# A change to a kernel

A Trainium2 kernel in raw Bass. Each change is traced through the code before it is run; then its result is given, and at the end why.

## The inputs

The reference program's inputs, by name, type and shape:

~~~text
L0_attn_hidden_states: float32 [4, 512, 128]
L0_attn_Wq: float32 [128, 128]
L0_attn_bq: float32 [128]
L0_attn_Wk: float32 [128, 128]
L0_attn_bk: float32 [128]
L0_attn_Wv: float32 [128, 128]
L0_attn_bv: float32 [128]
L0_attn_Wo: float32 [128, 128]
L0_attn_bo: float32 [128]
L0_attn_rel_emb: float32 [257, 8]
L0_attn_M: float32 [16, 8, 8]
L0_attn_z: float32 [16, 8]
L0_attn_gate_alpha: float32 []
L0_ffn_gate_w: float32 [128, 8]
L0_ffn_ew1: float32 [8, 128, 256]
L0_ffn_ew2: float32 [8, 128, 256]
L0_ffn_ew3: float32 [8, 256, 128]
L0_ffn_sw1: float32 [128, 256]
L0_ffn_sw2: float32 [128, 256]
L0_ffn_sw3: float32 [256, 128]
L1_attn_Wq_amp: float32 [128, 128]
L1_attn_Wk_amp: float32 [128, 128]
L1_attn_Wq_phi: float32 [128, 128]
L1_attn_Wk_phi: float32 [128, 128]
L1_attn_Wv: float32 [128, 128]
L1_attn_Wo: float32 [128, 128]
L1_attn_score_log_scale: float32 [16]
L1_ffn_gate_w: float32 [8, 128]
L1_ffn_w1: float32 [8, 128, 128]
L1_ffn_b1: float32 [8, 128]
L1_ffn_w2: float32 [8, 128, 128]
L1_ffn_b2: float32 [8, 128]
L1_ffn_w3: float32 [8, 128, 128]
L1_ffn_b3: float32 [8, 128]
L1_ffn_sw1: float32 [256, 128]
L1_ffn_sw2: float32 [256, 128]
L1_ffn_sw3: float32 [128, 256]
~~~

## The kernel

This version passes the check below. Parts that the changes do not touch are left out, as marked.

~~~python
from contextlib import ExitStack
from math import log, pi, sqrt
import numpy as np
import concourse.bass as bass
from concourse import mybir
F32 = mybir.dt.float32
BF16 = mybir.dt.bfloat16
ALU = mybir.AluOpType
ACT = mybir.ActivationFunctionType
AX = mybir.AxisListType
P = 128
B, S, D = 4, 512, 128
H, HD = 16, 8
T = S // P
E = 8
F0 = 256
HID = 128
REL = 128
NQ = 32
UQ = 64
NU = S // UQ
G2 = UQ // NQ
SLOTS = 6
ROWS = 2 * SLOTS * HD
Q_RUNS = ((0, 3), (3, 2), (5, 1))
K_RUNS = ((0, 3, 0), (3, 2, 1), (5, 1, 2))
RING = 14
TILE = H * UQ
NEG = -1e30
LN_EPS = 1e-5
B_H, B_U, B_O, B_PV, B_MISC, B_S = 0, 1, 2, 3, 4, 5
NSB = 3
COLS_A = [("WqT", D), ("WkT", D), ("WvT", D), ("gate0", E), ("MZ", D + H), ("ident", P), ("idx", E),
          ("bq", 1), ("bk", 1), ("e_near", 1), ("e_far", 1), ("alpha", 1), ("sls", 1), ("halfpi", 1),
          ("b1", E), ("b2", E), ("b3", E), ("mean8", P), ("maskn", P), ("maskt", P), ("bo", D), ("bv", D),
          ("WoT", D), ("sw1", F0), ("sw2", F0), ("sw3", 2 * D)]
COLS_B = [("ew1", E * F0), ("ew2", E * F0), ("ew3", E * 2 * D)]
COLS_C = [("Wqa", D), ("Wka", D), ("Wqp", D), ("Wkp", D), ("Wv1", D), ("WoT1", D), ("gate1", E),
          ("tw1", E * HID), ("tw2", E * D), ("tw3", E * HID), ("tsw1", F0), ("tsw2", F0), ("tsw3", 2 * D)]
def offsets(cols):
    at, out = 0, {}
    for name, n in cols:
        out[name] = (at, n)
        at += n
    return out, at
OFF_A, NA = offsets(COLS_A)
OFF_B, NB = offsets(COLS_B)
OFF_C, NC = offsets(COLS_C)
SLOTS0 = NU * T
AT_MAX, AT_SUB, AT_PV, AT_EVAC = 4, 8, 9, 12
AT_NATURAL, AT_BACK, AT_OUT = 17, 18, 19
NSLOT0 = (NU - 2) * T + AT_OUT + 1
FFN_BEFORE = 14
FFN_AT = {33: 14, 35: 15, 37: 16, 39: 17}
def program(nc, x, wa, wb, wc, etab, out):
    ctx = ExitStack()
    with ctx:
        def sb(name, shape, dt=F32):
            return ctx.enter_context(nc.sbuf_tensor(name, shape, dt))
        def sem(name):
            s = ctx.enter_context(nc.semaphore(name))
            return s
        per_batch = []
        def bsem(name):
            s = sem(name)
            per_batch.append(s)
            return s
        WA = sb("WA", [P, NA])
        WB = sb("WB", [P, NB])
        WC = sb("WC", [P, NC])
        def w(name, a=0, n=None):
            for off, t in ((OFF_A, WA), (OFF_B, WB), (OFF_C, WC)):
                if name in off:
                    at, width = off[name]
                    return t[:, at + a:at + a + (width if n is None else n)]
        ET = sb("ET", [ROWS, 4 * P], BF16)
        QBD = sb("QBD", [ROWS, H // 2, 2, S], BF16)
        KS = sb("KS", [P, 2, H // 2, S], BF16)
        QR = sb("QR", [P, H, S], BF16)
        KL = KS[:, :, :, :].rearrange("p a b s -> p (a b) s")
        QL = QR
        VP = sb("VP", [P, T, H, 32])
        RG = sb("RG", [P, RING * TILE])
        MB = sb("MB", [P, 2, TILE])
        X = sb("X", [P, T, D])
        XN = sb("XN", [P, T, D])
        XT = sb("XT", [P, S])
        G = sb("G", [P, T, D])
        TH = sb("TH", [P, S])
        AA = sb("AA", [P, S])
        HH = sb("HH", [P, 2, 2, S])
        ACC = sb("ACC", [P, T, D])
        SS = sb("SS", [P, T, D])
        R1 = sb("R1", [P, T, H * G2])
        M1 = sb("M1", [P, H * T])
        M2 = sb("M2", [H * G2, NQ])
        NM = sb("NM", [H * T, P])
        NR = sb("NR", [H * T, P])
        NMP = sb("NMP", [H * T, 3, P], BF16)
        CTX = sb("CTX", [P, 2, P])
        RDN = sb("RDN", [P, 4 * H])
        CN = sb("CN", [P, D])
        CT = sb("CT", [P, P])
        GBV = sb("GBV", [P, D])
        IDB = sb("IDB", [P, P], BF16)
        MKN = sb("MKN", [P, P], BF16)
        MKT = sb("MKT", [P, P], BF16)
# ... lines 108 to 116 left out
        WMK = sb("WMK", [P, T, 2 * E])
        WT = SS[0:2 * E, :, :].rearrange("p t d -> p (t d)")
        hb1 = sb("hb1", [P, E])
        def region(at, n, dt=F32):
            v = RG[:, at:at + n]
            return v if dt is F32 else v.bitcast(dt)
        F3 = region(0, 3 * S).rearrange("p (a s) -> p a s", a=3)
        R3 = region(3 * S, 3 * S).rearrange("p (a s) -> p a s", a=3)
        PARTS = region(6 * S, 9 * S // 2, BF16).rearrange("p (a c s) -> p a c s", a=3, c=3)
        QEO = region(11 * S, 3 * S, BF16).rearrange("p (a c s) -> p a c s", a=2, c=3)
        QMIN, QEX, SG, QMAX = (region((14 + i) * S, S) for i in range(4))
# ... lines 128 to 131 left out
        PCOL = (0, 512, 896, 1152)
        PH = 1280
        PL = region(0, 2 * 4 * PH).rearrange("p (b j n) -> p b j n", b=2, j=4)
        CT1 = region(20 * S, 2 * S).rearrange("p (a s) -> p a s", a=2)
        CN1 = region(22 * S, S).rearrange("p (t d) -> p t d", t=T)
        CTT = region(23 * S, S)
        XS = region(26 * S, 2 * S).rearrange("p (a s) -> p a s", a=2)
        YT = G[:, :, :].rearrange("p t d -> p (t d)")
        C3 = HH[:, 0, 0, :]
        HE = HH[:, 0, 1, :]
        CC = HH[:, 1, :, :]
        MBE = MB[:, :, :].rearrange("p b (a s) -> p b a s", a=2)
        PS = ctx.enter_context(nc.psum_tensor("PS", [P, 8, 512], F32))
        def bank(i, n=512, a=0):
            return PS[:, i, a:a + n]
        d_q = nc.dram_tensor("d_q", [3, HD, H, S], BF16).ap()
        d_k = nc.dram_tensor("d_k", [2, SLOTS, HD, H, S], BF16).ap()
        d_e = nc.dram_tensor("d_e", [6, HD, H, S], BF16).ap()
        d_m = nc.dram_tensor("d_m", [2, H * G2, NQ], F32).ap()
        d_c = nc.dram_tensor("d_c", [2, 3, 2, HD, H, S], BF16).ap()
        d_n = nc.dram_tensor("d_n", [3, H * T, P], BF16).ap()
        d_w = nc.dram_tensor("d_w", [2 * E, S], F32).ap()
        d_t = nc.dram_tensor("d_t", [3, 2 * HD, 4 * P], BF16).ap()
        s_wa, s_wb, s_wc, s_et, s_etd, s_etl = (sem(n) for n in ("wa_in", "wb_in", "wc_in", "etab_in", "etab_out", "etab_set"))
        s_pre_pool, s_pre_dve, s_gexp, s_etp = (sem(n) for n in ("pool_set", "dve_set", "gate_exp", "etab_parts"))
        s_arrived, s_cleared = sem("sequence_ended"), sem("semaphores_cleared")
        chain_dve, chain_act, chain_pool = sem("dve_step"), sem("act_step"), sem("pool_step")
        x_in, var_ready, rstd_ready, xn_ready, xt_ps, xt_ready = (bsem(n) for n in ("x_in", "var", "rstd", "xn", "xt_psum", "xt"))
        proj_q, proj_k, proj_v, logit_ps, qk_sb, v_set, logits_read = (
            bsem(n) for n in ("q_psum", "k_psum", "v_psum", "logits_psum", "qk_sbuf", "v_set", "logits_read"))
        qeo_zero, parts_ready, qeo_ready, dq_out, de_out, qk_in, rel_in = (
            bsem(n) for n in ("qeo_zero", "parts", "qeo", "parts_in_dram", "qeo_in_dram", "qk_stacked", "qrel_stacked"))
        qmin_ready, qexp_ready, sg_ready, glob_ps, g_ready = (bsem(n) for n in ("qmin", "qexp", "sigma", "global_psum", "global"))
        rdm_ready, rexp_ready = bsem("route_diff"), bsem("route_exp")
        hu_ps, th_ready, hh_ready, fo_ps, fo_used = (bsem(n) for n in ("hu_psum", "tanh", "hh", "ffn_psum", "ffn_added"))
        sc_ps, sc_copied, red_done, m1_ready, mt_ps, m2_ready = (
            bsem(n) for n in ("scores_psum", "scores_copied", "maxed", "max_of_keys", "max_transposed", "max_rows"))
        dm_out, mb_in0, mb_in1, sub_dve, sub_pool, p_ready, pv_done = (
            bsem(n) for n in ("max_in_dram", "max_spread_even", "max_spread_odd", "shifted_dve", "shifted_pool", "probs", "pv"))
        mb_in = (mb_in0, mb_in1)
        ctx_ready, nat_ps, cn_ready, back_ps, ct_ready, at_ps, ss_ready = (
            bsem(n) for n in ("ctx", "ctx_natural", "ctx_normed", "ctx_back_psum", "ctx_back", "attn_psum", "attn"))
        rest2_ready = bsem("rests_of_q_k")
        qmax_ready, kf_ready, hi_ready, rest_ready, mid_ready, kparts_ready, gn_ready, s_x0 = (
            bsem(n) for n in ("qmax", "k_far", "hi_parts", "rests", "mid_parts", "k_far_parts", "global_scaled", "x0"))
        ga_ready, x1_ready = bsem("gelu_tanh0"), bsem("x1")
        var1, rstd1, xn1, xt_ps1, xt1 = (bsem(n) for n in ("var1", "rstd1", "xn1", "xt_psum1", "xt1"))
        amp_ps, phi_ps, v_ps1, lg_ps1, z_sb, tp_sb, v_set1, lg_read1 = (
            bsem(n) for n in ("amp_psum", "phi_psum", "v_psum1", "logits_psum1", "amp_sbuf", "phase", "v_set1", "logits_read1"))
        nab_r, ex_r, u_r, ln_r, amp_r, sq_r, msq_ps, rt_r, abs_r, cos_r, parts1, dc_out, l1_in = (
            bsem(n) for n in ("neg_abs", "exp_abs", "one_plus", "ln", "amp", "amp_sq", "meansq_psum", "rms", "phase_abs",
                              "cos_sin", "parts1", "parts1_in_dram", "stacked1"))
        lge_r, lgx_r, wm_r, wt_ps, wt_r, dw_out, wb_in0, wb_in1, xs_r = (
            bsem(n) for n in ("l1_route_diff", "l1_route_exp", "weights1", "weights_psum", "weights_t", "weights_in_dram",
                              "expert_spread_even", "expert_spread_odd", "xs"))
        wb_in = (wb_in0, wb_in1)
        hu1_ps, th1_r, h1_r, fo1_ps, y_c, y_add, yt_ps, yn_r = (
            bsem(n) for n in ("hu1_psum", "tanh1", "hh1", "ffn1_psum", "expert_term", "y_added", "y_psum", "y_used"))
        s1_ps, s1_max, nmt_ps, nm_r, dn_out, nm_in = (
            bsem(n) for n in ("s1_psum", "s1_maxed", "max1_transposed", "neg_max", "neg_max_in_dram", "neg_max_in"))
        s2_ps, p1_r, pv1, ctx1, nat1_ps, cn1, back1_ps, ctt_r, at1_ps, ga1, xo_r, out_done = (
            bsem(n) for n in ("s2_psum", "probs1", "pv1", "ctx1", "ctx1_natural", "ctx1_normed", "ctx1_back_psum",
                              "ctx1_back", "attn1_psum", "gelu_tanh1", "x_out", "out_written"))
        cs_r = bsem("cos_sin_scaled")
        abz_r, hi1_r, rest1_r, mid1_r = (bsem(n) for n in ("amp_abs", "hi_parts1", "rests1", "mid_parts1"))
        groups = {}
        names = ("sync", "gpsimd", "tensor", "vector", "scalar")
        for i, s in enumerate(per_batch):
            groups.setdefault(names[i % 5], []).append(s)
        def end_sequence(eng, name, b, own=None):
            eng.sem_inc(s_arrived, 1)
            eng.wait_ge(s_arrived, (b + 1) * 5)
            eng.nop(nofuse=True)
            for s in groups[name] + ([own] if own is not None else []):
                eng.sem_clear(s)
            eng.sem_inc(s_cleared, 1)
            eng.wait_ge(s_cleared, (b + 1) * 5)
            eng.nop(nofuse=True)
        block = ctx.enter_context(nc.Block())
        @block.sync
        def _(sp):
            sp.dma_start(WA[:, :], wa).then_inc(s_wa, 16)
            sp.dma_start(TH[0:2 * HD, :], etab).then_inc(s_et, 16)
            sp.dma_start(WB[:, :], wb).then_inc(s_wb, 16)
# ... lines 216 to 219 left out
            for two in range(2):
                for first, n, part in K_RUNS:
                    for j in range(n):
                        r = two * SLOTS * HD + (first + j) * HD
                        sp.dma_start(ET[r:r + HD, :], d_t[part, two * HD:(two + 1) * HD, :]).then_inc(s_etl, 16)
            sp.dma_start(WC[:, :], wc).then_inc(s_wc, 16)
            with sp.Fori(0, B) as b:
# ... lines 227 to 235 left out
                for two in range(2):
                    for first, n in Q_RUNS:
                        r = two * SLOTS * HD + first * HD
                        sp.dma_start(QBD[r:r + n * HD, :, two, :],
                                     d_q[0:n].rearrange("c d (a t) s -> t (c d) a s", t=2)[two]).then_inc(qk_in, 16)
                    r = two * SLOTS * HD
                    for t in range(2):
                        sp.dma_start(KS[r:r + SLOTS * HD, t, :, :],
                                     d_k[t].rearrange("c d (a t) s -> t (c d) a s", t=2)[two]).then_inc(qk_in, 16)
                sp.wait_ge(qeo_ready, 1)
                sp.dma_start(d_e.rearrange("c d h s -> (d h) c s"), QEO.rearrange("p a c s -> p (a c) s")).then_inc(de_out, 16)
                sp.wait_ge(de_out, 16)
                for two in range(2):
                    for first, n in Q_RUNS:
                        r = two * SLOTS * HD + first * HD
                        sp.dma_start(QR[r:r + n * HD, :, :],
                                     d_e[3 * two:3 * two + n].rearrange("c d h s -> (c d) h s")).then_inc(rel_in, 16)
                for u in range(NU):
# ... lines 254 to 264 left out
                def spread(e):
                    if e >= 2:
                        sp.wait_ge(y_c, e - 1)
                        sp.wait_ge(xs_r, e - 1)
                    for a in range(2):
                        sp.dma_start(MBE[:, e % 2, a, :], d_w[a * E + e:a * E + e + 1, :].to_broadcast([P, S])
                                     ).then_inc(wb_in[e % 2], 16)
# ... lines 272 to 279 left out
                for first, n in Q_RUNS:
                    sp.dma_start(QL[2 * first * HD:2 * (first + n) * HD, :, :],
                                 d_c[0, 0:n].rearrange("c u d h s -> (c u d) h s")).then_inc(l1_in, 16)
                for first, n, part in K_RUNS:
                    r = 2 * first * HD
                    sp.dma_start(KL[r:r + 2 * n * HD, :, :],
                                 d_c[1, part:part + 1].rearrange("c u d h s -> c (u d) (h s)")
                                 .to_broadcast([n, 2 * HD, H * S])).then_inc(l1_in, 16)
                for e in range(2, E - 1):
                    spread(e)
                sp.wait_ge(nm_r, 1)
                sp.dma_start(d_n.rearrange("c r n -> r c n"), NMP[:, :, :]).then_inc(dn_out, 16)
                sp.wait_ge(dn_out, 16)
                sp.dma_start(QL[ROWS:ROWS + 3, :, :], d_n.rearrange("c (h t) n -> c h (t n)", h=H)).then_inc(nm_in, 16)
                spread(E - 1)
                sp.wait_ge(xo_r, 1)
                sp.dma_start(out[bass.ds(b * S, S), :].rearrange("(t p) d -> p t d", p=P), X[:, :, :]).then_inc(out_done, 16)
                sp.wait_ge(out_done, 16)
                end_sequence(sp, "sync", b)
        @block.gpsimd
        def _(pool):
            nc.gpsimd.memset(QBD[:, :, :, :], 0.0).then_inc(s_pre_pool, 1)
            nc.gpsimd.memset(VP[:, :, :, :], 0.0).then_inc(s_pre_pool, 1)
            nc.gpsimd.memset(half[:, :], -0.5).then_inc(s_pre_pool, 1)
            pool.wait_ge(s_pre_pool, 3)
            v2 = VP[:, :, :, :].rearrange("p t (a two) c -> p (t a) two c", two=2)
            for two in range(2):
                nc.gpsimd.memset(v2[:, :, two, 16 + 8 * two:24 + 8 * two], 1.0).then_inc(s_pre_pool, 1)
            pool.wait_ge(s_pre_pool, 5)
            with pool.Fori(0, B) as b:
                nc.gpsimd.memset(QEO.rearrange("p a c s -> p (a c s)").bitcast(F32), 0.0).then_inc(qeo_zero, 1)
                pool.wait_ge(var_ready, 1)
                nc.gpsimd.tensor_tensor(rs[:, :], ve[:, :], half[:, :], ALU.pow).then_inc(rstd_ready, 1)
                pool.wait_ge(qk_sb, 2)
                nc.gpsimd.tensor_scalar(QMIN, F3[:, 0, :], 0.0, None, ALU.min).then_inc(qmin_ready, 1)
                nc.gpsimd.tensor_scalar(F3[:, 2, 0:S // 2], F3[:, 1, 0:S // 2], w("e_near"), None, ALU.add).then_inc(kf_ready, 1)
                nc.gpsimd.tensor_scalar(F3[:, 2, S // 2:S], F3[:, 1, S // 2:S], w("e_far"), None, ALU.add).then_inc(kf_ready, 1)
                pool.wait_ge(hi_ready, 3)
                nc.gpsimd.tensor_tensor(R3[:, 2, :], F3[:, 2, :], PARTS[:, 2, 0, :], ALU.subtract).then_inc(rest_ready, 1)
                pool.wait_ge(mid_ready, 2)
                nc.gpsimd.tensor_tensor(PARTS[:, 2, 2, :], R3[:, 2, :], PARTS[:, 2, 1, :], ALU.subtract).then_inc(kparts_ready, 1)
                nc.gpsimd.tensor_scalar(QMAX, F3[:, 0, :], 0.0, None, ALU.max).then_inc(qmax_ready, 1)
                pool.wait_ge(qexp_ready, 1)
                pool.wait_ge(qmax_ready, 1)
                nc.gpsimd.tensor_tensor(SG, QMAX, QEX, ALU.add).then_inc(sg_ready, 1)
                pool.wait_ge(gn_ready, 1)
                nc.gpsimd.tensor_tensor(G[:, :, :], G[:, :, :], GBV[:, None, :].to_broadcast([P, T, D]), ALU.add).then_inc(g_ready, 1)
                for u in range(NU):
                    pool.wait_ge(mb_in[u % 2], 16 * (u // 2 + 1))
                    for kb in range(1, T):
                        tile = region((T * u + kb) % RING * TILE, TILE)
                        pool.wait_ge(red_done, T * u + kb + 1)
                        nc.gpsimd.tensor_tensor(tile, tile, MB[:, u % 2, :], ALU.subtract).then_inc(sub_pool, 1)
                pool.wait_ge(var1, 1)
                nc.gpsimd.tensor_tensor(rs[:, :], ve[:, :], half[:, :], ALU.pow).then_inc(rstd1, 1)
                pool.wait_ge(xt1, 1)
                def weighted(e):
                    pool.wait_ge(wb_in[e % 2], 32 * (e // 2 + 1))
                    if e == 0:
                        pool.wait_ge(dc_out, 16)
                    if e >= 2:
                        pool.wait_ge(hu1_ps, 2 + e - 1)
                    nc.gpsimd.tensor_tensor(XS[:, e % 2, :], XT[:, :], MBE[:, e % 2, 0, :], ALU.mult).then_inc(xs_r, 1)
                def added(e):
                    pool.wait_ge(y_c, e + 1)
                    if e:
                        pool.wait_ge(y_add, e)
                    nc.gpsimd.tensor_tensor(YT[:, :], YT[:, :], CC[:, e % 2, :], ALU.add).then_inc(y_add, 1)
                weighted(0)
                weighted(1)
                for e in range(E):
                    added(e)
                    if e + 2 < E:
                        weighted(e + 2)
                end_sequence(pool, "gpsimd", b)
        @block.tensor
        def _(pe):
            mm = nc.tensor.matmul
            pe.wait_ge(s_wa, 16)
            pe.wait_ge(s_pre_pool, 5)
            pe.wait_ge(s_pre_dve, 1)
            def transpose_tiles(done):
                for t in range(T):
                    last = nc.tensor.transpose(bank(B_MISC, P, t * P), XN[:, t, :], w("ident"))
                last.then_inc(done, 1)
            def ffn_step(s):
                e, fi = s // 2, s % 2
                a, c = (w("sw1", fi * P, P), w("sw2", fi * P, P)) if e == 0 else (
                    w("ew1", (e - 1) * F0 + fi * P, P), w("ew2", (e - 1) * F0 + fi * P, P))
                if s:
                    pe.wait_ge(hh_ready, s)
                mm(bank(B_H), a, XT[:, :], start=True, stop=True)
                mm(bank(B_U), c, XT[:, :], start=True, stop=True).then_inc(hu_ps, 1)
            def ffn_out(e):
                pe.wait_ge(hh_ready, 2 * e + 2)
                if e:
                    pe.wait_ge(fo_used, e)
                else:
                    pe.wait_ge(v_set, 1)
                for t in range(T):
                    for fi in range(2):
                        a = w("sw3", fi * D, D) if e == 0 else w("ew3", ((e - 1) * 2 + fi) * D, D)
                        last = mm(bank(B_O, P, t * P), HH[:, e % 2, fi, t * P:(t + 1) * P], a, start=fi == 0, stop=fi == 1)
                last.then_inc(fo_ps, 1)
            def ffn_one(s):
                ffn_step(s)
                if s >= 2 and s % 2 == 0:
                    ffn_out(s // 2 - 1)
            def score_tile(i):
                u, kb = i // T, i % T
                far = abs(u * UQ // P - kb) >= 2
                for g in range(G2):
                    n = G2 * i + g
                    ps = bank(B_S + n % NSB)
                    q0 = u * UQ + g * NQ
                    if n >= NSB:
                        pe.wait_ge(sc_copied, n - NSB + 1)
                    for a in range(H // 2):
                        last = mm(ps[:, a * 2 * NQ:(a + 1) * 2 * NQ], KS[0:ROWS, int(far), a, kb * P:(kb + 1) * P],
                                  QBD[:, a, :, q0:q0 + NQ], start=a == 0, stop=far and a == H // 2 - 1,
                                  skip_group_check=True)
                    if not far:
                        v = ps.rearrange("p (h q) -> p h q", h=H)
                        for j in range(NQ // 2):
                            at = kb * P - (q0 + 2 * j) + 2 * P
                            last = mm(v[:, :, 2 * j:2 * j + 2], ET[:, at:at + P], QR[0:ROWS, :, q0 + 2 * j:q0 + 2 * j + 2],
                                      start=False, stop=j == NQ // 2 - 1, skip_group_check=True)
                    last.then_inc(sc_ps, 1)
            def max_transpose(v):
                pe.wait_ge(m1_ready, v + 1)
                if v >= 4 and v % 2 == 0:
                    pe.wait_ge(ss_ready, (v - 4) // 2 + 1)
                elif v:
                    pe.wait_ge(m2_ready, v)
                nc.tensor.transpose(PS[0:H * G2, B_MISC, 0:P], M1[:, 0:H * G2], w("ident")).then_inc(mt_ps, 1)
            def pv(v, kb):
                pe.wait_ge(p_ready, T * v + kb + 1)
                if kb == 0:
                    if v:
                        pe.wait_ge(ctx_ready, v)
                    else:
                        pe.wait_ge(logits_read, 1)
                tile = region((T * v + kb) % RING * TILE, TILE).rearrange("p (h q) -> p h q", h=H)
                for half_ in range(2):
                    for two in range(2):
                        for j in range(4):
                            h = half_ * 8 + 2 * j + two
                            last = mm(PS[32 * j:32 * j + 32, B_PV, half_ * UQ:(half_ + 1) * UQ], VP[:, kb, h, :], tile[:, h, :],
                                      start=kb == 0 and half_ == 0 and two == 0, stop=kb == T - 1, skip_group_check=True)
                last.then_inc(pv_done, 1)
            def natural(c):
                pe.wait_ge(ctx_ready, 2 * c + 2)
                if c < T - 1:
                    pe.wait_ge(m2_ready, 2 * c + 4)
                else:
                    pe.wait_ge(ss_ready, c)
                for a in range(2):
                    last = nc.tensor.transpose(bank(B_MISC, P, a * P), CTX[:, a, :], w("ident"))
                last.then_inc(nat_ps, 1)
            def back(c):
                pe.wait_ge(cn_ready, c + 1)
                nc.tensor.transpose(bank(B_MISC, P), CN[:, :], w("ident")).then_inc(back_ps, 1)
            def attn_out(c):
                pe.wait_ge(ct_ready, c + 1)
                mm(bank(B_MISC, P), CT[:, :], w("WoT"), start=True, stop=True).then_inc(at_ps, 1)
            def ffn1_shared(s):
                pe.wait_ge(s_wc, 16)
                if s:
                    pe.wait_ge(h1_r, s)
                else:
                    pe.wait_ge(z_sb, 1)
                mm(bank(B_H), w("tsw1", s * P, P), XT[:, :], start=True, stop=True)
                mm(bank(B_U), w("tsw2", s * P, P), XT[:, :], start=True, stop=True).then_inc(hu1_ps, 1)
            def ffn1_shared_out():
                pe.wait_ge(h1_r, 2)
                pe.wait_ge(v_set1, 1)
                mm(bank(B_O), w("tsw3", 0, D), HH[:, 0, 0, :], start=True, stop=False)
                mm(bank(B_O), w("tsw3", D, D), HH[:, 0, 1, :], start=False, stop=True).then_inc(fo1_ps, 1)
            def expert1_in(e):
                pe.wait_ge(xs_r, e + 1)
                pe.wait_ge(h1_r, 2 + 2 * e)
                mm(bank(B_H), w("tw1", e * HID, HID), XS[:, e % 2, :], start=True, stop=True)
                mm(bank(B_U), w("tw3", e * HID, HID), XS[:, e % 2, :], start=True, stop=True).then_inc(hu1_ps, 1)
            def expert1_out(e):
                pe.wait_ge(h1_r, 2 + 2 * e + 2)
                pe.wait_ge(y_c, e) if e else pe.wait_ge(yn_r, 1)
                mm(bank(B_O), w("tw2", e * D, D), HE, start=True, stop=True).then_inc(fo1_ps, 1)
            def s1_bank(n, tile, heads):
                if n >= NSB:
                    pe.wait_ge(s1_max, n - NSB + 1)
                width = (tile + 1) * P
                ps = bank(B_S + n % NSB)
                for a, h in enumerate(heads):
                    o = ps[:, a * width:(a + 1) * width]
                    mm(o, QL[0:ROWS, h, tile * P:(tile + 1) * P], KL[0:ROWS, h, 0:width], start=a == 0, stop=False,
                       skip_group_check=True)
                    last = mm(o[:, tile * P:width], IDB[:, :], MKN[:, :], start=False, stop=True, skip_group_check=True)
                last.then_inc(s1_ps, 1)
            def s2_banks(n, h):
                for c, kbs in enumerate(((0,), (1,), (2, 3))):
                    i = 3 * n + c
                    if i >= NSB:
                        pe.wait_ge(p1_r, i - NSB + 1)
                    at = 0
                    for kb in kbs:
                        width = S - kb * P
                        o = bank(B_S + c, width, at)
                        mm(o, KL[0:ROWS + 3, h, kb * P:(kb + 1) * P], QL[0:ROWS + 3, h, kb * P:S], start=at == 0, stop=False,
                           skip_group_check=True)
                        last = mm(o[:, 0:P], IDB[:, :], MKT[:, :], start=False, stop=True, skip_group_check=True)
                        at += width
                    last.then_inc(s2_ps, 1)
            def pv1_group(gq):
                half_, two = gq // 2, gq % 2
                pe.wait_ge(p1_r, 12 * (gq + 1))
                if gq == 2:
                    pe.wait_ge(ctx1, 1)
                if gq == 0:
                    pe.wait_ge(lg_read1, 1)
                for kb in range(T):
                    for j in range(4):
                        h = half_ * 8 + 2 * j + two
                        last = mm(PS[32 * j:32 * j + 32, B_PV, kb * P:S], VP[:, kb, h, :],
                                  PL[:, gq % 2, j, PCOL[kb]:PCOL[kb] + S - kb * P],
                                  start=two == 0 and kb == 0, stop=two == 1 and kb == T - 1, skip_group_check=True)
                last.then_inc(pv1, 1)
            with pe.Fori(0, B) as b:
                pe.wait_ge(xn_ready, 1)
# ... lines 508 to 512 left out
                    last = mm(bank(B_O, P, t * P), XT[:, t * P:(t + 1) * P], w("WvT"), start=True, stop=True)
                last.then_inc(proj_v, 1)
                for t in range(T):
                    last = mm(bank(B_PV, E, t * E), XT[:, t * P:(t + 1) * P], w("gate0"), start=True, stop=True)
                last.then_inc(logit_ps, 1)
                pe.wait_ge(qk_sb, 2)
                ffn_one(0)
                ffn_one(1)
                pe.wait_ge(s_wb, 16)
                ffn_one(2)
                pe.wait_ge(sg_ready, 1)
                for t in range(T):
                    last = mm(bank(B_S + t // 2, D + H, t % 2 * (D + H)), SG[:, t * P:(t + 1) * P], w("MZ"), start=True, stop=True)
                last.then_inc(glob_ps, 1)
                for s in range(3, FFN_BEFORE):
                    ffn_one(s)
                pe.wait_ge(gn_ready, 1)
                pe.wait_ge(s_etl, 16 * 12)
                pe.wait_ge(qk_in, 16 * (6 + 4))
                pe.wait_ge(rel_in, 16 * 6)
                for i in range(NSLOT0):
                    if i < SLOTS0:
                        score_tile(i)
                    for v in range(NU):
                        if i == T * v + AT_MAX:
                            max_transpose(v)
                        if 0 <= i - T * v - AT_PV < T:
                            pv(v, i - T * v - AT_PV)
                    if i in FFN_AT:
                        ffn_one(FFN_AT[i])
                    for c in range(T):
                        if i == 2 * T * c + AT_NATURAL:
                            natural(c)
                        if i == 2 * T * c + AT_BACK:
                            back(c)
                        if i == 2 * T * c + AT_OUT:
                            attn_out(c)
                ffn_out(E)
                pe.wait_ge(xn1, 1)
                transpose_tiles(xt_ps1)
                pe.wait_ge(xt1, 1)
# ... lines 554 to 581 left out
                n = 0
                for tile in range(T):
                    per = (4, 2, 1, 1)[tile]
                    for h0 in range(0, H, per):
                        s1_bank(n, tile, range(h0, h0 + per))
                        n += 1
                        if n % 11 == 5:
# ... lines 589 to 630 left out
        def _(act):
            A = nc.scalar.activation
            act.wait_ge(s_wa, 16)
            A(gate_e, w("alpha"), ACT.Exp, scale=-1.0).then_inc(s_gexp, 1)
            def ffn_tanh(s):
                act.wait_ge(hu_ps, s + 1)
                if s:
                    act.wait_ge(hh_ready, s)
                A(TH[:, :], bank(B_H), ACT.Tanh, scale=0.5).then_inc(th_ready, 1)
            def exp_tile(v, kb):
                if kb == 0:
                    act.wait_ge(sub_dve, v + 1)
                else:
                    act.wait_ge(sub_pool, 3 * v + kb)
                tile = region((4 * v + kb) % RING * TILE, TILE)
                A(tile, tile, ACT.Exp, scale=1.0 / sqrt(HD)).then_inc(p_ready, 1)
            with act.Fori(0, B) as b:
                act.wait_ge(proj_q, 1)
# ... lines 649 to 662 left out
                act.wait_ge(parts_ready, 1)
                act.wait_ge(qeo_zero, 1)
                for a in range(2):
                    last = A(QEO[:, a, :, a::2], PARTS[:, 0, :, a::2], ACT.Copy)
# ... lines 667 to 670 left out
                A(e2[:, :], dm[:, :], ACT.Exp).then_inc(rexp_ready, 1)
                for s in range(3, FFN_BEFORE):
                    ffn_tanh(s)
                for i in range(NSLOT0):
                    if i < SLOTS0:
                        tile = region(i % RING * TILE, TILE).rearrange("p (h q) -> p h q", h=H)
                        if i >= RING:
                            act.wait_ge(pv_done, i - RING + 1)
                        for g in range(G2):
                            n = G2 * i + g
                            act.wait_ge(sc_ps, n + 1)
                            A(tile[:, :, g * NQ:(g + 1) * NQ], bank(B_S + n % NSB).rearrange("p (h q) -> p h q", h=H),
                              ACT.Copy).then_inc(sc_copied, 1)
                    for v in range(NU):
                        if 0 <= i - T * v - AT_SUB < T:
                            exp_tile(v, i - T * v - AT_SUB)
                        if i == T * v + AT_EVAC:
# ... lines 688 to 690 left out
                            A(CTX[:, :, v % 2 * UQ:(v % 2 + 1) * UQ], bank(B_PV, 2 * UQ).rearrange("p (a q) -> p a q", a=2),
                              ACT.Copy).then_inc(ctx_ready, 1)
                    if i in FFN_AT:
                        ffn_tanh(FFN_AT[i])
                act.wait_ge(fo_used, E + 1)
                A(TH[:, :], ACC[:, :, :].rearrange("p t d -> p (t d)"), ACT.Tanh, scale=0.5).then_inc(ga_ready, 1)
# ... lines 697 to 706 left out
                def tanh1(s, bias=None):
                    act.wait_ge(hu1_ps, s + 1)
                    if s >= 1:
                        act.wait_ge(h1_r, s if s < 3 else 2 + 2 * (s - 2))
                    A(TH[:, :], bank(B_H), ACT.Tanh, scale=0.5, **({} if bias is None else {"bias": bias})).then_inc(th1_r, 1)
# ... lines 712 to 726 left out
                A(LNU, NAB, ACT.Sin, scale=-pi, bias=w("halfpi")).then_inc(cos_r, 1)
                act.wait_ge(cs_r, 1)
                for t in range(2):
                    A(PARTS1[:, t, 0, :, :], CS4[:, t, :, :], ACT.Copy).then_inc(hi1_r, 1)
# ... lines 731 to 738 left out
                def exp1(n):
                    for c, (at, width) in enumerate(((0, 512), (512, 384), (896, 384))):
                        act.wait_ge(s2_ps, 3 * n + c + 1)
                        if n >= 8 and c == 0:
                            act.wait_ge(pv1, n // 4 - 1)
                        A(PL[:, n // 4 % 2, n % 4, at:at + width], bank(B_S + c, width), ACT.Exp).then_inc(p1_r, 1)
                for gq in range(4):
                    for j in range(4):
# ... lines 747 to 755 left out
                act.wait_ge(h1_r, 2 + 2 * E)
                A(TH[:, :], bank(B_O), ACT.Tanh, scale=0.5).then_inc(ga1, 1)
                end_sequence(act, "scalar", b)
        @block.vector
        def _(dve):
            V = nc.vector
            steps = [0]
            def link(ins):
                steps[0] += 1
                ins.then_inc(chain_dve, 1)
                dve.wait_ge(chain_dve, steps[0])
            dve.wait_ge(s_wa, 16)
            dve.wait_ge(s_gexp, 1)
            link(V.tensor_scalar(gate_s, gate_e, 1.0, None, ALU.add))
            link(V.reciprocal(gate, gate_s))
            V.tensor_scalar(omg, gate, -1.0, 1.0, ALU.mult, ALU.add)
            V.tensor_scalar(GBV[:, :], w("bv"), gate, None, ALU.mult)
            V.tensor_scalar(qbias, w("sls"), -0.5 * log(HD), None, ALU.add)
            V.memset(epsc, 1e-6)
            V.memset(KS[ROWS:P, :, :, :], 1.0)
            V.tensor_scalar(hb1[:, :], w("b1"), 0.5, None, ALU.mult)
            V.tensor_copy(IDB[:, :], w("ident"))
            V.tensor_copy(MKN[:, :], w("maskn"))
            link(V.tensor_copy(MKT[:, :], w("maskt")))
            dve.wait_ge(s_et, 16)
            ep = HH[0:2 * HD, 0, :, :].rearrange("p a s -> p (a s)").bitcast(BF16)[:, 0:3 * S].rearrange("p (c s) -> p c s", c=3)
            e_f, e_r = TH[0:2 * HD, :], AA[0:2 * HD, :]
            link(V.tensor_copy(ep[:, 0, :], e_f))
            link(V.tensor_tensor(e_r, e_f, ep[:, 0, :], ALU.subtract))
            link(V.tensor_copy(ep[:, 1, :], e_r))
            V.tensor_tensor(ep[:, 2, :], e_r, ep[:, 1, :], ALU.subtract).then_inc(s_etp, 1)
            dve.wait_ge(s_etp, 1)
            dve.wait_ge(s_etd, 16)
            V.engine_nop().then_inc(s_pre_dve, 1)
            dve.wait_ge(s_pre_dve, 1)
            dve.wait_ge(s_pre_pool, 5)
            pre = steps[0]
            dve.nop(nofuse=True)
            dve.sem_clear(chain_dve)
            steps[0] = 0
            def norm_stats(done):
                for t in range(T):
                    last = V.bn_stats(st[:, t, :], X[:, t, :])
                link(last)
                for t in range(T):
                    last = V.bn_aggr(mv[:, t, :], st[:, t, :])
                link(last)
                V.tensor_scalar(ve[:, :], mv[:, :, 1], LN_EPS, None, ALU.add).then_inc(done, 1)
            def norm_apply(rstd, done):
                dve.wait_ge(rstd, 1)
                for t in range(T):
                    last = V.tensor_scalar(XN[:, t, :], X[:, t, :], mv[:, t, 0:1], rs[:, t:t + 1], ALU.subtract, ALU.mult)
                last.then_inc(done, 1)
            def set_v(ready, done):
                dve.wait_ge(ready, 1)
                v = bank(B_O).rearrange("p (a two d) -> p a two d", two=2, d=HD)
                o = VP[:, :, :, :].rearrange("p t (a two) c -> p (t a) two c", two=2)
                for two in range(2):
                    last = V.tensor_copy(o[:, :, two, 8 * two:8 * two + 8], v[:, :, two, :])
                last.then_inc(done, 1)
            def over(v):
                return v[:, :, None].to_broadcast([P, T, E])
            idx = w("idx")[:, None, :].to_broadcast([P, T, E])
            def first_max(a, m, oh):
                link(V.tensor_reduce(m, a, AX.X, ALU.max))
                link(V.tensor_tensor(KEY[:, :, :], a, over(m), ALU.is_equal))
                link(V.tensor_tensor(KEY[:, :, :], KEY[:, :, :], idx, ALU.mult))
                link(V.tensor_reduce(km[:, :], KEY[:, :, :], AX.X, ALU.max))
                link(V.tensor_tensor(oh, KEY[:, :, :], over(km), ALU.is_equal))
            def without(a, oh):
                link(V.scalar_tensor_tensor(out=a, in0=oh, scalar=-3e38, in1=a, op0=ALU.mult, op1=ALU.add))
            def split(full, rest, parts):
                link(V.tensor_copy(parts[0], full))
                link(V.tensor_tensor(rest, full, parts[0], ALU.subtract))
                link(V.tensor_copy(parts[1], rest))
                return V.tensor_tensor(parts[2], rest, parts[1], ALU.subtract)
            def ffn_hh(s):
                e, fi = s // 2, s % 2
                dve.wait_ge(th_ready, s + 1)
                link(V.scalar_tensor_tensor(out=AA[:, :], in0=TH[:, :], scalar=1.0, in1=bank(B_H), op0=ALU.add, op1=ALU.mult))
                if e >= 2:
                    dve.wait_ge(fo_ps, e - 1)
                V.tensor_tensor(HH[:, e % 2, fi, :], AA[:, :], bank(B_U), ALU.mult).then_inc(hh_ready, 1)
                dve.wait_ge(hh_ready, s + 1)
            def ffn_acc(e):
                dve.wait_ge(fo_ps, e + 1)
                if e == 0:
                    link(V.tensor_scalar(ACC[:, :, :].rearrange("p t d -> p (t d)"), bank(B_O), 0.5, None, ALU.mult))
                else:
                    for t in range(T):
                        last = V.scalar_tensor_tensor(out=ACC[:, t, :], in0=bank(B_O, P, t * P), scalar=W8[:, t, e - 1:e],
                                                      in1=ACC[:, t, :], op0=ALU.mult, op1=ALU.add)
                    link(last)
                V.engine_nop().then_inc(fo_used, 1)
            def ffn_dve(s):
                ffn_hh(s)
                if s >= 2 and s % 2 == 0:
                    ffn_acc(s // 2 - 1)
            def silu_mix(th_done, f, s_attn, done):
                dve.wait_ge(th_done, 1)
                link(V.scalar_tensor_tensor(out=AA[:, :], in0=TH[:, :], scalar=1.0, in1=f, op0=ALU.add, op1=ALU.mult))
                link(V.tensor_tensor(AA[:, :], AA[:, :], s_attn, ALU.mult))
                xf = X[:, :, :].rearrange("p t d -> p (t d)")
                return V.scalar_tensor_tensor(out=xf, in0=AA[:, :], scalar=0.5, in1=xf, op0=ALU.mult, op1=ALU.add)
            with dve.Fori(0, B) as b:
# ... lines 861 to 901 left out
                last.then_inc(gn_ready, 1)
                for s in range(3, FFN_BEFORE):
                    ffn_dve(s)
                for i in range(NSLOT0):
                    if i < SLOTS0:
                        u, kb = i // T, i % T
                        tile = region(i % RING * TILE, TILE)
                        dve.wait_ge(sc_copied, G2 * (i + 1))
                        if kb == 0 and u:
                            dve.wait_ge(m1_ready, u)
                        V.tensor_reduce(R1[:, kb, :], tile.rearrange("p (a c) -> p a c", c=32), AX.X, ALU.max,
                                        apply_transpose=True).then_inc(red_done, 1)
                        if kb == T - 1:
                            dve.wait_ge(red_done, i + 1)
                            if u:
# ... lines 917 to 919 left out
                    for v in range(NU):
                        if i == T * v + AT_MAX:
                            dve.wait_ge(mt_ps, v + 1)
                            if v:
                                dve.wait_ge(dm_out, 16 * v)
                            V.tensor_reduce(M2[:, :], PS[0:H * G2, B_MISC, 0:P].rearrange("c (a i) -> c i a", i=NQ),
                                            AX.X, ALU.max).then_inc(m2_ready, 1)
                        if i == T * v + AT_SUB:
                            tile = region(T * v % RING * TILE, TILE)
                            dve.wait_ge(mb_in[v % 2], 16 * (v // 2 + 1))
                            V.tensor_tensor(tile, tile, MB[:, v % 2, :], ALU.subtract).then_inc(sub_dve, 1)
                    if i in FFN_AT:
                        ffn_dve(FFN_AT[i])
                    for c in range(T):
                        if i == 2 * T * c + AT_NATURAL:
# ... lines 935 to 980 left out
                def shared_hh(s):
                    dve.wait_ge(th1_r, s + 1)
                    link(V.scalar_tensor_tensor(out=AA[:, :], in0=TH[:, :], scalar=1.0, in1=bank(B_H), op0=ALU.add, op1=ALU.mult))
                    link(V.tensor_scalar(AA[:, :], AA[:, :], 0.5, None, ALU.mult))
                    V.tensor_tensor(HH[:, 0, s, :], AA[:, :], bank(B_U), ALU.mult).then_inc(h1_r, 1)
                    dve.wait_ge(h1_r, s + 1)
# ... lines 987 to 1000 left out
                V.tensor_tensor(CS4[:, :, 0, :], ex2, LNU.rearrange("p (t s) -> p t s", t=2), ALU.mult)
                V.tensor_tensor(CS4[:, :, 1, :], ex2, U1.rearrange("p (t s) -> p t s", t=2), ALU.mult).then_inc(cs_r, 1)
                for t in range(2):
                    dve.wait_ge(hi1_r, t + 1)
# ... lines 1005 to 1009 left out
                def expert_h(e):
                    dve.wait_ge(th1_r, 3 + e)
                    link(V.tensor_scalar(AA[:, :], TH[:, :], 0.5, 0.5, ALU.mult, ALU.add))
                    if e:
                        dve.wait_ge(fo1_ps, e + 1)
                    V.scalar_tensor_tensor(out=HE, in0=bank(B_H), scalar=w("b1", e, 1), in1=AA[:, :],
                                           op0=ALU.add, op1=ALU.mult).then_inc(h1_r, 1)
                    V.scalar_tensor_tensor(out=C3, in0=bank(B_U), scalar=w("b3", e, 1), in1=MBE[:, e % 2, 1, :],
                                           op0=ALU.add, op1=ALU.mult).then_inc(h1_r, 1)
                    dve.wait_ge(h1_r, 2 + 2 * e + 2)
                def expert_y(e):
                    dve.wait_ge(fo1_ps, e + 2)
                    if e >= 2:
                        dve.wait_ge(y_add, e - 1)
                    V.scalar_tensor_tensor(out=CC[:, e % 2, :], in0=bank(B_O), scalar=w("b2", e, 1), in1=C3,
                                           op0=ALU.add, op1=ALU.mult).then_inc(y_c, 1)
                    dve.wait_ge(y_c, e + 1)
# ... lines 1027 to 1029 left out
                n = 0
                for tile in range(T):
                    per = (4, 2, 1, 1)[tile]
                    for h0 in range(0, H, per):
                        width = (tile + 1) * P
                        dve.wait_ge(s1_ps, n + 1)
                        V.tensor_reduce(M1[:, :].rearrange("p (h t) -> p h t", t=T)[:, h0:h0 + per, tile],
                                        bank(B_S + n % NSB, per * width).rearrange("p (a k) -> p a k", k=width),
                                        AX.X, ALU.max).then_inc(s1_max, 1)
                        n += 1
# ... lines 1040 to 1068 left out
def kernel(**inputs):
# ... lines 1070 to 1072 left out
    def col(v):
        return np.asarray(v).reshape(P, 1)
    by_dim = np.arange(D).reshape(H, HD).T.ravel()
    def a0(n):
        return g["L0_attn_" + n]
    def f0(n):
        return g["L0_ffn_" + n]
    def a1(n):
        return g["L1_attn_" + n]
    def f1(n):
        return g["L1_ffn_" + n]
# ... lines 1084 to 1092 left out
    def rows(v):
        return np.broadcast_to(v[None, :], (P, v.shape[0]))
    def two(v):
        return v.reshape(2, P, -1).transpose(1, 0, 2).reshape(P, -1)
    rel = a0("rel_emb")
    parts = {
# ... lines 1099 to 1102 left out
        "alpha": np.broadcast_to(a0("gate_alpha").reshape(1, 1), (P, 1)), "sls": col(np.tile(a1("score_log_scale"), HD)),
# ... lines 1104 to 1116 left out
    def pack(cols):
        return np.ascontiguousarray(np.concatenate([parts[n].reshape(P, k) for n, k in cols], 1, dtype=np.float32))
# ... lines 1119 to 1123 left out
    }
    nc = bacc.Bacc("TRN2", target_bir_lowering=False, num_devices=1)
    args = [nc.dram_tensor(n, a.shape, mybir.dt.from_np(a.dtype), kind="ExternalInput").ap() for n, a in arrays.items()]
    args.append(nc.dram_tensor("out", (B * S, D), F32, kind="ExternalOutput").ap())
# ... lines 1128 to 1131 left out
~~~

## The check

Each version is built for the chip and then run in the instruction-level simulator with its race detector on. The run must end, and the outputs must be finite and agree with the reference within bounds. A version can fail by a data race, a semaphore race, a deadlock, NaN or inf, wrong values, a read of memory that it has not written, or a refusal by the build. The simulator fills memory that was never written with NaN and refuses most reads of bytes that still belong to an earlier tile.

## Change 1, to the kernel above

~~~diff
--- before.py
+++ after.py
@@ -50,8 +50,8 @@
 AT_MAX, AT_SUB, AT_PV, AT_EVAC = 4, 8, 9, 12
 AT_NATURAL, AT_BACK, AT_OUT = 17, 18, 19
 NSLOT0 = (NU - 2) * T + AT_OUT + 1
-FFN_BEFORE = 14
-FFN_AT = {33: 14, 35: 15, 37: 16, 39: 17}
+FFN_BEFORE = 10
+FFN_AT = {30: 10, 31: 11, 32: 12, 33:13, 34: 14, 35: 15, 37: 16, 39: 17}
 def program(nc, x, wa, wb, wc, etab, out):
     ctx = ExitStack()
     with ctx:
@@ -73,8 +73,8 @@
                 if name in off:
                     at, width = off[name]
                     return t[:, at + a:at + a + (width if n is None else n)]
-        ET = sb("ET", [ROWS, 4 * P], BF16)
-        QBD = sb("QBD", [ROWS, H // 2, 2, S], BF16)
+        ET = sb("ET", [P, 4 * P], BF16)
+        QBD = sb("QBD", [P, H // 2, 2, S], BF16)
         KS = sb("KS", [P, 2, H // 2, S], BF16)
         QR = sb("QR", [P, H, S], BF16)
         KL = KS[:, :, :, :].rearrange("p a b s -> p (a b) s")
@@ -192,7 +192,7 @@
         s2_ps, p1_r, pv1, ctx1, nat1_ps, cn1, back1_ps, ctt_r, at1_ps, ga1, xo_r, out_done = (
             bsem(n) for n in ("s2_psum", "probs1", "pv1", "ctx1", "ctx1_natural", "ctx1_normed", "ctx1_back_psum",
                               "ctx1_back", "attn1_psum", "gelu_tanh1", "x_out", "out_written"))
-        cs_r = bsem("cos_sin_scaled")
+        cs_r, qr_zero = bsem("cos_sin_scaled"), bsem("rows_above_zero")
         abz_r, hi1_r, rest1_r, mid1_r = (bsem(n) for n in ("amp_abs", "hi_parts1", "rests1", "mid_parts1"))
         groups = {}
         names = ("sync", "gpsimd", "tensor", "vector", "scalar")
@@ -308,6 +308,9 @@
             pool.wait_ge(s_pre_pool, 5)
             with pool.Fori(0, B) as b:
                 nc.gpsimd.memset(QEO.rearrange("p a c s -> p (a c s)").bitcast(F32), 0.0).then_inc(qeo_zero, 1)
+                pool.wait_ge(qeo_zero, 1)
+                nc.gpsimd.memset(QR[ROWS:P, :, :].rearrange("p h s -> p (h s)").bitcast(F32), 0.0).then_inc(qr_zero, 1)
+                pool.wait_ge(qr_zero, 1)
                 pool.wait_ge(var_ready, 1)
                 nc.gpsimd.tensor_tensor(rs[:, :], ve[:, :], half[:, :], ALU.pow).then_inc(rstd_ready, 1)
                 pool.wait_ge(qk_sb, 2)
@@ -395,14 +398,14 @@
                     if n >= NSB:
                         pe.wait_ge(sc_copied, n - NSB + 1)
                     for a in range(H // 2):
-                        last = mm(ps[:, a * 2 * NQ:(a + 1) * 2 * NQ], KS[0:ROWS, int(far), a, kb * P:(kb + 1) * P],
+                        last = mm(ps[:, a * 2 * NQ:(a + 1) * 2 * NQ], KS[:, int(far), a, kb * P:(kb + 1) * P],
                                   QBD[:, a, :, q0:q0 + NQ], start=a == 0, stop=far and a == H // 2 - 1,
                                   skip_group_check=True)
                     if not far:
                         v = ps.rearrange("p (h q) -> p h q", h=H)
                         for j in range(NQ // 2):
                             at = kb * P - (q0 + 2 * j) + 2 * P
-                            last = mm(v[:, :, 2 * j:2 * j + 2], ET[:, at:at + P], QR[0:ROWS, :, q0 + 2 * j:q0 + 2 * j + 2],
+                            last = mm(v[:, :, 2 * j:2 * j + 2], ET[:, at:at + P], QR[:, :, q0 + 2 * j:q0 + 2 * j + 2],
                                       start=False, stop=j == NQ // 2 - 1, skip_group_check=True)
                     last.then_inc(sc_ps, 1)
             def max_transpose(v):
@@ -471,7 +474,7 @@
                 ps = bank(B_S + n % NSB)
                 for a, h in enumerate(heads):
                     o = ps[:, a * width:(a + 1) * width]
-                    mm(o, QL[0:ROWS, h, tile * P:(tile + 1) * P], KL[0:ROWS, h, 0:width], start=a == 0, stop=False,
+                    mm(o, QL[:, h, tile * P:(tile + 1) * P], KL[:, h, 0:width], start=a == 0, stop=False,
                        skip_group_check=True)
                     last = mm(o[:, tile * P:width], IDB[:, :], MKN[:, :], start=False, stop=True, skip_group_check=True)
                 last.then_inc(s1_ps, 1)
@@ -484,7 +487,7 @@
                     for kb in kbs:
                         width = S - kb * P
                         o = bank(B_S + c, width, at)
-                        mm(o, KL[0:ROWS + 3, h, kb * P:(kb + 1) * P], QL[0:ROWS + 3, h, kb * P:S], start=at == 0, stop=False,
+                        mm(o, KL[:, h, kb * P:(kb + 1) * P], QL[:, h, kb * P:S], start=at == 0, stop=False,
                            skip_group_check=True)
                         last = mm(o[:, 0:P], IDB[:, :], MKT[:, :], start=False, stop=True, skip_group_check=True)
                         at += width
@@ -530,6 +533,7 @@
                 pe.wait_ge(s_etl, 16 * 12)
                 pe.wait_ge(qk_in, 16 * (6 + 4))
                 pe.wait_ge(rel_in, 16 * 6)
+                pe.wait_ge(qr_zero, 1)
                 for i in range(NSLOT0):
                     if i < SLOTS0:
                         score_tile(i)
@@ -773,6 +777,7 @@
             V.tensor_scalar(qbias, w("sls"), -0.5 * log(HD), None, ALU.add)
             V.memset(epsc, 1e-6)
             V.memset(KS[ROWS:P, :, :, :], 1.0)
+            V.memset(ET[ROWS:P, :], 0.0)
             V.tensor_scalar(hb1[:, :], w("b1"), 0.5, None, ALU.mult)
             V.tensor_copy(IDB[:, :], w("ident"))
             V.tensor_copy(MKN[:, :], w("maskn"))
~~~

### Trace

1. Hunks in order.
 - `FFN_BEFORE` goes from 14 to 10. `FFN_AT` gains 30:10, 31:11, 32:12, 33:13, and step 14 moves to slot 34 (banks B_H, B_U, B_O; TH, AA, HH, ACC).
 - `ET` and `QBD` grow from 96 to 128 partitions.
 - A new per-batch semaphore `qr_zero` follows `cs_r`.
 - Pool gains a wait on `qeo_zero`, a memset of `QR[ROWS:P]` and a wait on `qr_zero`.
 - `score_tile`, `s1_bank` and `s2_banks` contract over all 128 partitions of KS/QBD, ET/QR, QL/KL.
 - PE gains `pe.wait_ge(qr_zero, 1)` before the slot loop.
 - DVE gains `V.memset(ET[ROWS:P, :], 0.0)`.

2. FFN coverage. Steps 0 to 2 run before the global matmul, `range(3, 10)` gives 3 to 9, and slots 30, 31, 32, 33, 34, 35, 37, 39 give 10 to 17. All 18 steps run once and in order on PE, ACT and DVE, since all three read the same constants. NSLOT0 = 6*4+19+1 = 44, so slot 39 exists. `ffn_out(E)` after the loop waits `hh_ready` 18, which step 17 provides.

3. Can a moved step close a waiting cycle? Slot 30 first.
 - PE: `score_tile(30)`, `pv(5,1)` (p_ready 22, from ACT slot 29), then `ffn_one(10)`. That waits `hh_ready` 10, which step 9 gave before the loop. Its `ffn_out(4)` waits `fo_used` 4, given by `ffn_acc(3)` in step 8.
 - ACT: the copies, `exp_tile(5,2)`, then `ffn_tanh(10)` on `hu_ps` 11, which PE has incremented in this slot.
 - DVE: the reduce of tile 30 on `sc_copied` 62, then `ffn_dve(10)` on `th_ready` 11. With e=5 it waits `fo_ps` 4, given by step 8, and then `ffn_acc(4)` waits `fo_ps` 5 from PE slot 30.
 None of these waits needs slot 31.

4. Slot 31. PE `score_tile(31)` has n = 62, 63 and needs `sc_copied` 60 and 61, from ACT slots 29 and 30. ACT's ring reuse needs `pv_done` 18, long past. `pv(5,2)` needs p_ready 23, which ACT issues in slot 30 before its tanh. `ffn_one(11)` needs `hh_ready` 11 from DVE slot 30. DVE does the key maximum for u=7 before `ffn_dve(11)`. The chain goes only backwards.

5. Slot 32 is the crowded one.
 - PE: `pv(5,3)` on p_ready 24 (ACT slot 31), then `max_transpose(7)` on `m1_ready` 8 (DVE slot 31) and `m2_ready` 7, then `ffn_one(12)` with `ffn_out(5)` on `fo_used` 5, from DVE slot 30.
 - DVE: the v loop meets v=6 first (32 = 24+8), subtracting on `mb_in[0]` from the maximum of slot 28, then v=7 on `mt_ps` 8, then the FFN step.
 - ACT: evacuation of v=5 on the `pv(5,3)` just named, `exp_tile(6,0)` on `sub_dve` 7, then tanh(12).
 DVE's subtract precedes its FFN step, so ACT is not held by its own tanh. No cycle.

6. Slots 33 and 34. In 33 the FFN step 13 comes before `natural(2)` on PE, and on DVE `ffn_dve(13)` likewise precedes the natural branch. `natural(2)` waits `ctx_ready` 6 (ACT slot 32) and `m2_ready` 8 (DVE slot 32). In 34, `ffn_one(14)` needs `hh_ready` 14 from slot 33, and `ffn_out(6)` needs `fo_used` 6 from step 12 in slot 32. `back(2)` follows it. Step 16 at slot 37 calls `ffn_out(7)`, whose `fo_used` 7 comes from step 14. This closes.

7. Did the four removed early steps order anything that the scores rely on? Score copies overwrite RG from offset 0, where F3, PARTS and SG lived. PE still waits `gn_ready`, `qk_in` 160 and `rel_in` 96 before slot 0, and ACT writes RG only after `sc_ps`. SG and the B_S global results are covered by `gn_ready`, and QEO's reading DMA by `de_out` before `rel_in`. None of these passes through FFN steps 10 to 13. The FFN banks 0, 1, 2 are disjoint from PV bank 3, MISC bank 4 and score banks 5 to 7, so later overlap brings no bank conflict. Lines 861 to 901, DVE's part before `gn_ready`, are left out, but DVE issues them ahead of that increment.

8. Rows 96 to 127 of each operand: who writes them?
 - QBD: Pool's `memset(QBD[:, :, :, :], 0.0)` now spans 128 partitions, and PE waits `s_pre_pool` 5. The QBD DMAs end at row 48+40+8 = 96.
 - KS: `V.memset(KS[ROWS:P, ...], 1.0)`. The K DMAs cover rows 0 to 47 and 48 to 95, and KL's end at 80+16 = 96.
 - ET: the new memset precedes the linked `MKT` copy, whose completion DVE awaits before `engine_nop().then_inc(s_pre_dve, 1)`. PE waits that. The Trainium skill on PSUM says VectorE's queue is strict FIFO, so the later copy's completion covers the memset. The ET DMAs end at row 96, so they do not overlap.
 - QR: Pool's memset, with PE waiting `qr_zero` 1 before slot 0. The `rel_in` DMAs end at 96.
 Scores gain 1*0 and 0*0 terms: no change in value and no NaN.

9. Layer 1. QL is QR, KL is KS. `s1_bank` now reads QL rows 96 to 98, which `d_n` later overwrites with the negative maxima. In batch 0 these rows are zero from the memset. In batch 1 they hold batch 0's maxima until Pool zeroes them again, since the memset is inside `pool.Fori`. So s1 gains 0*1. In s2, rows 96 to 98 carry the three maximum parts times 1 as before, and rows 99 to 127 add 0*1.

10. Is the DMA into `QL[ROWS:ROWS + 3]` ordered after the new s1 reads? Sync waits `nm_r` and then `dn_out`. `nm_r` follows the transposed M1, and M1 is filled by DVE reduces each behind `dve.wait_ge(s1_ps, n + 1)` up to the last n. All s1 matmuls have completed by then. The exact `nm_r` producer is among left-out lines, but its data needs the whole of M1.

11. Memset against the earlier batch's s2 reads and `nm_in` write: all five engines pass `end_sequence` before the next trip. PE's s2 completions are consumed through `p1_r` before the output is written, and sync waits `out_done`. Ordered.

12. Legality. `QR[ROWS:P]` flattens 16*512 contiguous bf16 to 8192, and the bitcast gives 4096 fp32 elements. Start partition 96 is a quadrant start. Pool writes SBUF only. The ET memset is 512 bf16 on 32 partitions. A contraction of 128 equals the array height, and both operands start at partition 0. A tensor of 96 partitions already reserves its bytes on all 128, so SBUF does not grow.

13. Semaphores. The printed names give 129 per batch plus 15 others, so 145 after the change, against the 256 on the core, of which some are reserved. `qr_zero` lands at index 125, in sync's group, and `abz_r` and its three fellows shift by one group. Every clear is behind `wait_ge(s_arrived, (b + 1) * 5)`, so the clearing engine does not matter. `qr_zero` has one increment per trip, awaited by Pool and PE before they arrive. `qeo_zero` gains a second waiter, harmless.

14. Weighing: every moved FFN step waits only on earlier work, and each newly read row has a writer ordered before PE. The riskiest access is `QL[:, h, ...]` in `s1_bank`, which reads rows that carry maxima from the batch before. The memset inside Pool's loop with `pe.wait_ge(qr_zero, 1)` closes it, and `nm_r` closes the other side. The forecast is a pass.

Verdict before the run: it passes the check (chance of passing: 90 in 100).

### Result

The version passed the check.

## Why change 1 passed

A near version failed with a data race:

~~~text
RaceCondition: Serialization hazard (Pool instruction with Q7 core 6 writing SBUF partitions 96-111 then Pool instruction with Q7 core 0 writing SBUF partitions 96-111): the earlier instruction is Pool instruction #5 and engine Pool is only synchronized with Pool instructions through #4 when the current instruction issues; two Q7 cores both reading, or both writing, the same 16 SBUF partitions at the same time can corrupt data and hang the Pool engine (seen on trn2 hardware). Make the Pool engine wait for the earlier instruction's completion before it issues the current one.
Earlier instruction:
[cut]
~~~

From that version to this one:

~~~diff
--- before.py
+++ after.py
@@ -300,15 +300,16 @@
         def _(pool):
             nc.gpsimd.memset(QBD[:, :, :, :], 0.0).then_inc(s_pre_pool, 1)
-            nc.gpsimd.memset(ET[ROWS:P, :], 0.0).then_inc(s_pre_pool, 1)
             nc.gpsimd.memset(VP[:, :, :, :], 0.0).then_inc(s_pre_pool, 1)
             nc.gpsimd.memset(half[:, :], -0.5).then_inc(s_pre_pool, 1)
-            pool.wait_ge(s_pre_pool, 4)
+            pool.wait_ge(s_pre_pool, 3)
             v2 = VP[:, :, :, :].rearrange("p t (a two) c -> p (t a) two c", two=2)
             for two in range(2):
                 nc.gpsimd.memset(v2[:, :, two, 16 + 8 * two:24 + 8 * two], 1.0).then_inc(s_pre_pool, 1)
-            pool.wait_ge(s_pre_pool, 6)
+            pool.wait_ge(s_pre_pool, 5)
             with pool.Fori(0, B) as b:
                 nc.gpsimd.memset(QEO.rearrange("p a c s -> p (a c s)").bitcast(F32), 0.0).then_inc(qeo_zero, 1)
+                pool.wait_ge(qeo_zero, 1)
                 nc.gpsimd.memset(QR[ROWS:P, :, :].rearrange("p h s -> p (h s)").bitcast(F32), 0.0).then_inc(qr_zero, 1)
+                pool.wait_ge(qr_zero, 1)
                 pool.wait_ge(var_ready, 1)
                 nc.gpsimd.tensor_tensor(rs[:, :], ve[:, :], half[:, :], ALU.pow).then_inc(rstd_ready, 1)
@@ -359,5 +360,5 @@
             mm = nc.tensor.matmul
             pe.wait_ge(s_wa, 16)
-            pe.wait_ge(s_pre_pool, 6)
+            pe.wait_ge(s_pre_pool, 5)
             pe.wait_ge(s_pre_dve, 1)
             def transpose_tiles(done):
@@ -777,4 +778,5 @@
             V.memset(epsc, 1e-6)
             V.memset(KS[ROWS:P, :, :, :], 1.0)
+            V.memset(ET[ROWS:P, :], 0.0)
             V.tensor_scalar(hb1[:, :], w("b1"), 0.5, None, ALU.mult)
             V.tensor_copy(IDB[:, :], w("ident"))
@@ -792,5 +794,5 @@
             V.engine_nop().then_inc(s_pre_dve, 1)
             dve.wait_ge(s_pre_dve, 1)
-            dve.wait_ge(s_pre_pool, 6)
+            dve.wait_ge(s_pre_pool, 5)
             pre = steps[0]
             dve.nop(nofuse=True)
~~~

The riskiest spot is Pool's new memset of `QR[ROWS:P, :, :]`. Its operand starts at partition 96, so Q7 core 0 writes 96-111. The `QEO` memset just before starts at 0, so core 6 writes those partitions. The Trainium skill's GPSIMD page says consecutive Pool instructions are no barrier between cores; the message forbids two cores writing the same 16 partitions at once. `pool.wait_ge(qeo_zero, 1)` holds the QR memset until QEO is complete. `pool.wait_ge(qr_zero, 1)` then holds the next Pool instruction, the `rs` power, whose operands start at partition 0 again; `var_ready` alone would not order the two Pool instructions.

The near version lacked both waits and also had `nc.gpsimd.memset(ET[ROWS:P, :], 0.0)` directly after the QBD memset. The message's pair, core 6 then core 0 on 96-111, is likely QBD then ET, the first such neighbours in program order; QEO then QR has the same form. In this version ET's rows are set by VectorE, so that Pool pair is gone.

The rest holds because each row 96 to 127 that the 128-row matmuls read has an ordered writer: Pool for QBD and QR, VectorE for KS and ET. The moved FFN steps wait only on earlier work.

On a chip. No chip run of this version is shown, and a pass in the simulator leaves that open.

The trace in hindsight. The forecast was right. Steps 8 and 9 carried it, by naming the writer of each newly read row, and steps 3 to 6 showed that the moved FFN steps close no cycle. The recount gives 129 per-batch semaphores plus 15 others, 145 with `qr_zero`, and NSLOT0 44.

The trace missed the sharpest risk: it never set the QR memset beside its Pool neighbours. Step 13 calls the added `qeo_zero` waiter "harmless" without seeing that it keeps two cores off partitions 96-111. Steps 4 and 5 (key maximum, `m1_ready`), 7 and 10 rested partly on left-out lines; the run met no fault there. The pass settles the simulator's view of steps 8 to 11.

To carry over. When a change adds a GpSimd instruction whose operand starts above partition 0, count its Q7 cores from that start and compare them with the Pool instructions just before and after; where different cores touch the same 16 partitions, look for a wait on the earlier one's completion.
